# A change to a kernel

A Trainium2 kernel in raw Bass. Each change is traced through the code before it is run; then its result is given, and at the end why.

## The inputs

From the reference program:

~~~python
kernel_name = 'mk_adaln_ffn_d1_seqx_r8_3508ba'
_drawn_inputs = setup_inputs
def setup_inputs(seed: int=0):
    np.random.seed(seed)
    _w = jnp.asarray
    def _rec_inputs():
        import jax
        import jax.numpy as jnp
        _rk = jax.random.key(seed)
        x = -7.109e-05 + 0.9999 * jax.random.normal(jax.random.fold_in(_rk, 1), (32, 32, 256), jnp.float32)
        _lenS = 32 - jax.random.randint(jax.random.fold_in(_rk, 7), (32,), 0, max(1, 32 // 4) + 1, jnp.int32)
        _lenS2 = 32 - jax.random.randint(jax.random.fold_in(_rk, 8), (32,), 0, max(1, 32 // 4) + 1, jnp.int32)
        itok_B_1_198 = jax.random.randint(jax.random.fold_in(_rk, 11), (32,), 1, 199, jnp.int32)
        return (x, itok_B_1_198)
    x, itok_B_1_198 = _rec_inputs()
    def _L0_cond_setup():
        import jax, jax.numpy as jnp
        import numpy as np
        B, C, T = (128, 32, 256)
        S, D = (200, 32)
        key = jax.random.key(seed)
        k1, k2, k3 = jax.random.split(key, 3)
        x = jax.random.normal(k1, (B, C, T), dtype=jnp.float32)
        conditions = jax.random.randint(k2, (B,), 0, S, dtype=jnp.int64)
        weights = jax.random.normal(k3, (S, C, D), dtype=jnp.float32) / jnp.sqrt(jnp.float32(C))
        return {'x': x, 'conditions': conditions, 'weights': weights}
    _L0_cond_all = _L0_cond_setup()
    _L0_cond_in = {k: v for k, v in _L0_cond_all.items() if k in ('weights',)}
    del _L0_cond_all
    def _L0_ffn_setup():
        import jax, jax.numpy as jnp
        import numpy as np
        TOP_K = 4
        key = jax.random.key(seed)
        ks = jax.random.split(key, 8)
        B, S, D, E, H, HS = (2, 256, 256, 16, 128, 512)
        scaled = lambda k, shape, fan: jax.random.normal(k, shape, jnp.float32) * fan ** (-0.5)
        return {'x': jax.random.normal(ks[0], (B, S, D), jnp.float32), 'w_router': scaled(ks[1], (D, E), D), 'we1': scaled(ks[2], (E, D, H), D), 'we3': scaled(ks[3], (E, D, H), D), 'we2': scaled(ks[4], (E, H, D), H), 'ws1': scaled(ks[5], (D, HS), D), 'ws3': scaled(ks[6], (D, HS), D), 'ws2': scaled(ks[7], (HS, D), HS)}
    _L0_ffn_all = _L0_ffn_setup()
    _L0_ffn_in = {k: v for k, v in _L0_ffn_all.items() if k in ('w_router', 'we1', 'we3', 'we2', 'ws1', 'ws3', 'ws2')}
    del _L0_ffn_all
    return {'x': x, 'itok_B_1_198': itok_B_1_198, 'L0_cond_weights': _L0_cond_in['weights'], 'L0_ffn_w_router': _L0_ffn_in['w_router'], 'L0_ffn_we1': _L0_ffn_in['we1'], 'L0_ffn_we3': _L0_ffn_in['we3'], 'L0_ffn_we2': _L0_ffn_in['we2'], 'L0_ffn_ws1': _L0_ffn_in['ws1'], 'L0_ffn_ws3': _L0_ffn_in['ws3'], 'L0_ffn_ws2': _L0_ffn_in['ws2']}
def setup_inputs(seed=0):
    import zlib
    import numpy as np
    out = dict(_drawn_inputs(seed))
    spreads = {}
    factors = {}
    for name, (base, spread) in spreads.items():
        noise = np.random.default_rng([zlib.crc32(name.encode()), seed]).standard_normal(out[name].shape)
        drawn = base * np.exp(spread * noise) if base else spread * noise
        out[name] = jnp.asarray(drawn.astype(out[name].dtype))
    for name, factor in factors.items():
        out[name] = (out[name] * factor).astype(out[name].dtype)
    return out
~~~

## The kernel

This version passes the check below. Parts that the changes do not touch are left out, as marked.

~~~python
from contextlib import ExitStack
import numpy as np
import concourse.bass as bass
from concourse import mybir
ALU = mybir.AluOpType
ACT = mybir.ActivationFunctionType
AX = mybir.AxisListType
F32 = mybir.dt.float32
BF16 = mybir.dt.bfloat16
F32R = mybir.dt.float32r
I32 = mybir.dt.int32
U32 = mybir.dt.uint32
P = 128
TOP_K = 4
def adaln_ffn(nc, x, itok, cond_w, w_router, we1, we3, we2, ws1, ws3, ws2, out):
    B, C, D = x.shape
    E, _, H = we1.shape
    HS = ws1.shape[1]
    T = B * C
    KD = D // P
    TT = T // P
    Q = P // C
    HALF = T // 2
    TH = HALF // P
    NSH = HS // H
    WC = 2 * KD * H + D
    FRONT = 2
    STEPS = 2 * FRONT
    LAST_STEP = 2 * NSH
    UNITS = FRONT + E
    RAW = 4
    TK = TT * TOP_K
    TILES = T * TOP_K // P
    ITEMS = TILES + E - 1
    PAIRS = (ITEMS + 1) // 2
    ITEMS_UP = 2 * PAIRS
    RESULTS = T * TOP_K
    RING = 3
    LAG = 2
    SRING = 4
    WARM = 8
    ITEM_LOW = 7
    LATE = 3
    RAW_PLACE = [2, 3, 4, 5, 6, 7, 0, 1, 8]
    HI_ROWS = [2, 3]
    HI_G = [[4, 5], [6, 7], [8, 9], [10, 11, 12, 13, 14]]
    LO_STEP = [[], [2, 3], [4, 5], [6, 7, 8, 9, 10, 11, 12, 13, 14]]
    SPLIT = {0: UNITS - 3, 1: UNITS - 2, 2: UNITS - 1, 6: UNITS, 12: UNITS + 1}
    FREED = [T // P - 1, 2 * T // P]
    PE_TILES = [5, 6, 7]
    BACK_ORDER = [0, 1, 5, 2, 6, 3, 7, 4]
    LATE_ITEM = {UNITS - LATE + i: T // P * (TOP_K - LATE + i) for i in range(LATE)}
    assert C * C == T and NSH == RAW and NSH == 2 * FRONT and E % RAW == 0 and H == P and D == 2 * H and HALF == 512 and TH == 4 and TK == TILES
    with ExitStack() as ctx:
        def sb(name, shape, dt=F32):
            return ctx.enter_context(nc.sbuf_tensor(name, shape, dt))
        def sem(name):
            return ctx.enter_context(nc.semaphore(name))
        cond_of = nc.dram_tensor("cond_of", [B, C * C], F32).ap()
        y_of = nc.dram_tensor("y_of", [T, D], F32).ap()
        sent = nc.dram_tensor("sent", [RESULTS, D], F32).ap()
        result = nc.dram_tensor("result", [RESULTS, D], F32).ap()
# ... lines 63 to 69 left out
        store_t = sb("store_t", [P, E + TILES, D])
        wr = sb("wr", [P, KD, E])
        wr_pair = sb("wr_pair", [P, KD, 2, E], F32R)
        ident = sb("ident", [P, P])
# ... lines 74 to 85 left out
        top_d = sb("top_d", [P, TT, TOP_K])
        top_e = sb("top_e", [P, TT, TOP_K])
        top_w = sb("top_w", [P, TT, TOP_K])
        top_s = sb("top_s", [P, TT])
        top_r = sb("top_r", [P, TT])
        count_i = sb("count_i", [P, TILES], I32)
        count_r = sb("count_r", [P, P], BF16)
        part_i = sb("part_i", [P, 1], I32)
        part = sb("part", [P, 1])
# ... lines 95 to 116 left out
        parts = sb("parts", [P, 4, E])
# ... lines 118 to 121 left out
        below = sb("below", [P, ITEMS_UP])
        valid = sb("valid", [P, ITEMS_UP])
        item_e_i = sb("item_e_i", [1, PAIRS + 1, 4], I32)
        item_t_i = sb("item_t_i", [1, ITEMS_UP], I32)
        merged = store_t
        xs = store_t[:, E:E + TILES, :]
        pick = store_t[:, E - 1, :].bitcast(BF16).rearrange("p (t k e) -> p t k e", k=TOP_K, e=E)
        def early(first, tiles):
            return xs[:, first:first + tiles, :].rearrange("p t d -> p (t d)")
# ... lines 131 to 142 left out
            "p (m n) -> p m n", m=4)
        raw_late = store_t[:, 0:15, :].rearrange("p (k a) d -> p k (a d)", k=5)
        xt = w_raw[:, 2:4, :].rearrange("p k n -> p (k n)").rearrange("p (r i d) -> p r i d", i=2, d=D)
        diag = xs[:, TILES // 2:TILES // 2 + 2 * len(PE_TILES), :].rearrange("p t (k c) -> p (t k) c", c=P).rearrange(
            "p (n k) c -> p n k c", k=TOP_K)
        back_in = w_lo[:, :, :].rearrange("p e n -> p (e n)")[:, E * WC - TT * TOP_K * D:E * WC].bitcast(F32).rearrange(
            "p (t k d) -> p t k d", t=TT, k=TOP_K)
        gate_ps = [ctx.enter_context(nc.psum_tensor(f"gate_ps{h}", [P, HALF], F32)) for h in range(2)]
        up_ps = [ctx.enter_context(nc.psum_tensor(f"up_ps{h}", [P, HALF], F32)) for h in range(2)]
        down_ps = [[ctx.enter_context(nc.psum_tensor(f"down_ps{h}{j}", [P, HALF], F32)) for j in range(2)]
# ... lines 153 to 155 left out
        lg_ps = down_ps[1][1]
        rank_ps = down_ps[1][1]
        dest_ps = down_ps[1][0][:, 0:3 * TILES].rearrange("p (m j) -> p m j", m=3)
        item_ps = up_ps[0][:, 0:4 * ITEMS_UP].rearrange("p (m n) -> p m n", m=4)
        row_ps = [down_ps[0][0], down_ps[0][1], gate_ps[1], up_ps[1]]
        xt_ps, gu_ps, out_ps = ([b[:, :].rearrange("p (i d) -> p i d", i=2) for b in banks] for banks in (gate_ps, up_ps, down_ps[1]))
        gt_ps = [b[:, 0:2 * P].rearrange("p (i d) -> p i d", i=2) for b in down_ps[0]]
# ... lines 163 to 169 left out
        cond_kept = sem("cond_kept")
        cond_in = sem("cond_in")
# ... lines 172 to 174 left out
        zeroed = sem("zeroed")
# ... lines 176 to 198 left out
        items_out = sem("items_out")
        items_done = sem("items_done")
# ... lines 201 to 203 left out
        dve_lo = sem("dve_lo")
# ... lines 205 to 207 left out
        g_done = sem("g_done")
# ... lines 209 to 211 left out
        added = sem("added")
# ... lines 213 to 225 left out
        t_merged = sem("t_merged")
        result_out = [sem(f"result_out{r}") for r in range(SRING)]
        diag_done = sem("diag_done")
# ... lines 229 to 231 left out
        weight_done = sem("weight_done")
        back = [sem(f"back{t}") for t in range(TT)]
        combined = [sem(f"combined{t}") for t in range(TT)]
# ... lines 235 to 240 left out
        def w_slot(n):
            return E - FRONT + n if n < FRONT else (n - FRONT) % E
        def raw_slot(n):
            return RAW_PLACE[n % 9]
        def raw(n):
            if n >= UNITS:
                return w_raw[:, n - UNITS, :]
            k = raw_slot(n)
            return w_raw[:, k, :] if k < RAW else raw_late[:, k - RAW, :]
        def raw_uses(n):
            return n // 9 + 1
        def high_of(n):
            return w_hi[:, w_slot(n), :]
        def low_of(n):
            return w_lo[:, w_slot(n), :]
        def shared_unit(u):
            return u if u < FRONT else UNITS + u - FRONT
        def w13(w, m, k):
            at = (k * 2 + m) * H
            return w[:, at:at + H]
        def w2(w):
            return w[:, 2 * KD * H:WC]
        def of(w, e, a, b):
            return w[:, bass.ds(e, 1), a:b].rearrange("p a n -> p (a n)")
        def spread(v, n):
            return v.rearrange("p (a b) -> p a b", b=1).to_broadcast((v.shape[0], v.shape[1], n))
        def repeat(v, n):
            return v.rearrange("p (b a) -> p b a", b=1).to_broadcast((v.shape[0], n, v.shape[1]))
        def pair_at(i, d):
            return i - d if 0 <= i - d < PAIRS else None
        def halves(n):
            return 1 if ITEMS % 2 and n == PAIRS - 1 else 2
        def combine(dve, t):
            dve.wait_ge(back[t], 16)
            for k in range(TOP_K):
                if k:
                    dve.wait_ge(combined[t], k)
                dve.scalar_tensor_tensor(out=acc[:, t, :], in0=back_in[:, t, k, :], scalar=top_w[:, t, k:k + 1], in1=acc[:, t, :],
                                         op0=ALU.mult, op1=ALU.add).then_inc(combined[t], 1)
        def store(eng, t):
            if t not in PE_TILES:
                eng.wait_ge(combined[t], TOP_K)
            eng.wait_ge(added, 5 + t // 2)
            eng.dma_start(out_tiles[:, t, :], acc[:, t, :]).then_inc(out_done, 16)
        block = ctx.enter_context(nc.Block())
        @block.sync
        def _(sp):
            for q in range(2):
                sp.dma_start(itok_rows[q * B:(q + 1) * B, :], itok.rearrange("(b a) -> b a", a=1)).then_inc(itok_in, 16)
            for h in range(2):
                sp.dma_start(acc[:, TH * h:TH * h + TH, :], x_tiles[:, TH * h:TH * h + TH, :]).then_inc(x_in[h], 16)
            def load(n):
                if n < FRONT or n >= UNITS:
                    u = n if n < FRONT else n - UNITS + FRONT
                    s1, s3 = (w.rearrange("(k p) (s h) -> s p k h", p=P, h=H)[u] for w in (ws1, ws3))
                    s2 = ws2[u * H:(u + 1) * H, :]
                else:
                    s1, s3 = (w.rearrange("e (k p) h -> e p k h", p=P)[n - FRONT] for w in (we1, we3))
                    s2 = we2[n - FRONT]
                landed = last_in[n - UNITS] if n >= UNITS else w_in[raw_slot(n)]
                for m, s in enumerate((s1, s3)):
                    dst = raw(n)[:, 0:2 * KD * H].rearrange("p (k m h) -> p k m h", k=KD, m=2)[:, :, m, :]
                    sp.dma_start(dst, s).then_inc(landed, 16)
                sp.dma_start(raw(n)[:, 2 * KD * H:WC], s2).then_inc(landed, 16)
            sp.wait_ge(cond_kept, 64)
            load(0)
            sp.wait_ge(cond_in, 16 * Q)
            for n in range(1, UNITS):
                if n >= 9:
                    sp.wait_ge(dve_lo, n - 9 + 1)
                load(n)
            def copy_pair(n):
                registers = [sp.alloc_register(f"tile{n}_{i}") for i in range(2)]
                sp.load(registers, item_t_i[0:1, 2 * n:2 * n + 2])
                tiles = [sp.snap(r, donate=True, min_val=0, max_val=TILES - 1) for r in registers]
                if n >= RING:
                    sp.wait_ge(t_turned, n - RING + 1)
                for i in range(2):
                    j = 2 * n + i
                    if j < TILES:
                        sp.wait_ge(tile_in[j % TT], 16 * (j // TT + 1))
                    sp.dma_start(xt[:, n % RING, i, :], xs[:, bass.ds(tiles[i], 1), :].rearrange("p a d -> p (a d)")).then_inc(xt_in[n % RING], 16)
            sp.wait_ge(items_done, 4)
            sp.wait_ge(dve_lo, 11)
            for n in range(PAIRS):
                copy_pair(n)
                if n == RING:
                    sp.wait_ge(dve_lo, UNITS - 1)
                    for u in range(UNITS, UNITS + NSH - FRONT):
                        load(u)
            for r in range(SRING):
                sp.wait_ge(result_out[r], 16 * (TILES // SRING))
            for t in BACK_ORDER:
                src = result.rearrange("(t p k) d -> t p (k d)", p=P, k=TOP_K)[t]
                sp.dma_start(back_in[:, t, :, :].rearrange("p k d -> p (k d)"), src).then_inc(back[t], 16)
        @block.gpsimd
        def _(pool):
# ... lines 338 to 369 left out
        def _(act):
# ... lines 371 to 380 left out
            def high(n):
                if n >= UNITS:
                    act.wait_ge(last_in[n - UNITS], 48)
                    act.wait_ge(t_down, FREED[n - UNITS] // 2 + 1)
                else:
                    act.wait_ge(w_in[raw_slot(n)], 48 * raw_uses(n))
                    if n >= E:
                        act.wait_ge(down_done, 2 * (n - E + 1))
                act.activation(high_of(n), raw(n), ACT.Copy).then_inc(act_hi, 1)
# ... lines 390 to 413 left out
            def shared_silu(s):
                h = s % 2
                act.wait_ge(gate_done, s + 1)
                if s >= 2:
                    act.wait_ge(g_done, s - 1)
                if s == 1:
                    act.wait_ge(slot_done, 1)
                act.activation(sil[:, h, :], gate_ps[h][:, :], ACT.Silu).then_inc(silu_done, 1)
            def shared_high(s):
                h = s % 2
                act.wait_ge(g_done, s + 1)
                if s >= 2:
                    act.wait_ge(down_done, s - 1)
                act.activation(g_hi[:, h, :], g[:, h, :], ACT.Copy).then_inc(g_hi_done, 1)
            for s in range(STEPS):
# ... lines 429 to 439 left out
                for n in HI_G[s]:
                    high(n)
            def zero(j):
                act.activation(merged[:, j, :], part[:, 0:1].to_broadcast((P, D)), ACT.Copy, scale=0.0).then_inc(t_zero, 1)
            act.wait_ge(zeroed, 2)
            act.wait_ge(dve_lo, UNITS - LATE)
            zero(0)
            for i in range(PAIRS + LAG):
                if (n := pair_at(i, 2)) is not None:
                    b, m = n % 2, halves(n)
                    act.wait_ge(t_g_turned, n + 1)
                    act.activation(tg[0][:, b, 0:m, :], gt_ps[b][:, 0:m, :], ACT.Copy).then_inc(t_g_hi, 1)
                if (n := pair_at(i, 0)) is not None:
                    b, m = n % 2, halves(n)
# ... lines 454 to 456 left out
                    b, m = n % 2, halves(n)
                    act.wait_ge(t_gate_up, n + 1)
                    act.activation(t_sil[:, b, 0:m, :], gu_ps[b][:, 0:m, 0:H], ACT.Silu).then_inc(t_silu, 1)
                for j in range(2 * i + 1, min(2 * i + 3, TILES)):
                    if j == 12:
                        act.wait_ge(dve_lo, UNITS)
                    zero(j)
                if i in SPLIT:
                    high(SPLIT[i])
            for s in range(STEPS, LAST_STEP):
                shared_silu(s)
                shared_high(s)
            for t in range(TT):
# ... lines 470 to 472 left out
        def _(dve):
# ... lines 474 to 484 left out
            def step(ins):
                done[0] += 1
                ins.then_inc(route, 1)
            def chain(ins):
                step(ins)
                dve.wait_ge(route, done[0])
# ... lines 491 to 494 left out
            def low(n):
                dve.wait_ge(act_hi, n + 1)
                dve.tensor_tensor(low_of(n), raw(n), high_of(n).bitcast(F32), ALU.subtract).then_inc(dve_lo, 1)
# ... lines 498 to 503 left out
            def gated(s):
                h = s % 2
                dve.wait_ge(silu_done, s + 1)
                dve.wait_ge(up_done, s + 1)
                if s >= 2:
                    dve.wait_ge(g_hi_done, s - 1)
                    dve.wait_ge(g_lo_done, s - 1)
                dve.tensor_tensor(g[:, h, :], sil[:, h, :], up_ps[h][:, :], ALU.mult).then_inc(g_done, 1)
            def gated_low(s):
                h = s % 2
                dve.wait_ge(g_hi_done, s + 1)
                if s >= 2:
                    dve.wait_ge(down_done, s - 1)
                dve.tensor_tensor(g_lo[:, h, :], g[:, h, :], g_hi[:, h, :].bitcast(F32), ALU.subtract).then_inc(g_lo_done, 1)
# ... lines 518 to 551 left out
            def item_bounds():
                chain(dve.tensor_copy(span_i[:, 0, :], base_e[:, :]))
                chain(dve.tensor_scalar(span_i[:, 1, :], end_e[:, :], float(P - 1), None, ALU.add))
                chain(dve.tensor_scalar(span_i[:, :, :], span_i[:, :, :], P.bit_length() - 1, None, ALU.logical_shift_right))
                chain(dve.tensor_tensor(spanned[:, :], span_i[:, 1, :], span_i[:, 0, :], ALU.subtract))
                chain(dve.scalar_tensor_tensor(out=sums[:, 1, :], in0=count, scalar=1.0, in1=spanned[:, :], op0=ALU.min, op1=ALU.mult))
                chain(dve.tensor_tensor_scan(end_i[:, :], ones_e[:, :], sums[:, 1, :], 0.0, ALU.mult, ALU.add))
                chain(dve.tensor_tensor(base_i[:, :], end_i[:, :], sums[:, 1, :], ALU.subtract))
            def item_rows():
                step(dve.tensor_scalar(ended[:, :], end_i[:, :], part[:, 0:1], None, ALU.is_le))
                chain(dve.tensor_scalar(begun[:, :], base_i[:, :], part[:, 0:1], None, ALU.is_le))
                step(dve.tensor_tensor(parts[:, 0:3, :], repeat(ended[:, :], 3), sums[:, :, :], ALU.mult))
                chain(dve.tensor_tensor(parts[:, 3, :], begun[:, :], count, ALU.mult))
                chain(dve.tensor_reduce(found[:, :], parts[:, :, :], AX.X, ALU.add))
                chain(dve.tensor_copy(first_i[:, :], found[:, 2:3]))
                chain(dve.tensor_scalar(first_i[:, :], first_i[:, :], P.bit_length() - 1, None, ALU.logical_shift_right))
                chain(dve.tensor_tensor(first_t[:, :], first_i[:, :], found[:, 1:2], ALU.subtract))
                chain(dve.tensor_scalar(first_t[:, :], first_t[:, :], part[:, 0:1], float(TILES - 1), ALU.add, ALU.min))
                step(dve.tensor_scalar(about[:, 0:1], found[:, 0:1], float(E - 1), None, ALU.min))
                step(dve.tensor_copy(about[:, 1:2], first_t[:, :]))
                chain(dve.scalar_tensor_tensor(out=about[:, 2:4], in0=first_t[:, 0:1].to_broadcast((P, 2)), scalar=-float(P), in1=found[:, 2:4],
                                               op0=ALU.mult, op1=ALU.add))
                dve.tensor_tensor(spread_items, repeat(ident[0:ITEMS_UP, 0:ITEMS_UP], 4), spread(about[0:ITEMS_UP, :], ITEMS_UP),
                                  ALU.mult).then_inc(item_table, 1)
            def rows_hot(c):
                r = slice(TT * c, TT * c + TT)
                dve.tensor_tensor(row_hot[:, r, :], repeat(count_r[:, :], TT), spread(row_f[:, r], P), ALU.is_equal).then_inc(row_hot_done, 1)
# ... lines 579 to 588 left out
            chain(dve.reciprocal(top_r[:, :], top_s[:, :]))
            dve.scalar_tensor_tensor(out=top_w[:, :, :], in0=top_e[:, :, :], scalar=TOP_K / (TOP_K + 1.0),
                                     in1=spread(top_r[:, :], TOP_K), op0=ALU.mult, op1=ALU.mult).then_inc(weight_done, 1)
            dve.wait_ge(inverted, 1)
            chain(dve.tensor_copy(token_f[:, :], dest_ps[:, 0, :]))
            chain(dve.tensor_tensor(token_f[:, :], token_f[:, :], dest_ps[:, 1, :], ALU.add))
            dve.tensor_copy(token_i[:, :], token_f[:, :]).then_inc(token_done, 1)
            dve.scalar_tensor_tensor(out=back_i[:, :], in0=token_f[:, :], scalar=float(TOP_K), in1=dest_ps[:, 2, :],
                                     op0=ALU.mult, op1=ALU.add).then_inc(back_done, 1)
            gated_low(1)
            for n in LO_STEP[1]:
                low(n)
            for s in range(2, STEPS):
                gated(s)
                gated_low(s)
                for n in LO_STEP[s]:
                    low(n)
                    if n == ITEM_LOW:
                        dve.wait_ge(items_out, 1)
                        dve.wait_ge(zeroed, 2)
                        pair_e = item_ps[0:1, 0, :].rearrange("p (n i) -> p n i", i=2)
                        dve.tensor_copy(item_e_i[:, 0:PAIRS, 0:2], pair_e).then_inc(items_done, 1)
                        dve.tensor_copy(item_e_i[:, 1:PAIRS + 1, 2:4], pair_e).then_inc(items_done, 1)
                        dve.tensor_copy(item_t_i[:, :], item_ps[0:1, 1, :]).then_inc(items_done, 1)
                        chain(dve.tensor_scalar(below[:, :], item_ps[:, 3, :], part[:, 0:1], None, ALU.is_gt))
                        dve.scalar_tensor_tensor(out=valid[:, :], in0=item_ps[:, 2, :], scalar=part[:, 0:1], in1=below[:, :],
                                                 op0=ALU.is_le, op1=ALU.mult).then_inc(items_done, 1)
            def add_shared(h, steps):
                dve.wait_ge(down_done, steps)
                for j in range(2):
                    t = TH * h + 2 * j
                    if steps > STEPS:
                        for u in (t, t + 1):
                            if u not in PE_TILES:
                                dve.wait_ge(combined[u], TOP_K)
                    dve.scalar_tensor_tensor(out=acc[:, t:t + 2, :], in0=down_ps[h][j][:, :].rearrange("p (i d) -> p i d", i=2),
                                             scalar=1.0 / (TOP_K + 1), in1=acc[:, t:t + 2, :], op0=ALU.mult, op1=ALU.add).then_inc(added, 1)
            registers = [dve.alloc_register(f"merge{n}") for n in range(ITEMS_UP)]
            dve.wait_ge(items_done, 4)
            dve.load(registers[0:ITEMS_UP // 2], item_t_i[0:1, 0:ITEMS_UP // 2])
            dve.load(registers[ITEMS_UP // 2:ITEMS_UP], item_t_i[0:1, ITEMS_UP // 2:ITEMS_UP])
            tiles = [dve.snap(r, donate=True, min_val=0, max_val=TILES - 1) for r in registers]
            for i in range(PAIRS + LAG):
                if (n := pair_at(i, 2)) is not None:
                    b, m = n % 2, halves(n)
# ... lines 634 to 638 left out
                    dve.wait_ge(t_x_hi, n + 1)
                    dve.tensor_tensor(tx[1][b][:, 0:m, :], xt_ps[b][:, 0:m, :], tx[0][b][:, 0:m, :].bitcast(F32),
                                      ALU.subtract).then_inc(t_x_lo, 1)
                if (n := pair_at(i, 1)) is not None:
                    b, m = n % 2, halves(n)
                    dve.wait_ge(t_silu, n + 1)
                    dve.tensor_tensor(t_gated[:, b, 0:m, :], t_sil[:, b, 0:m, :], gu_ps[b][:, 0:m, H:2 * H], ALU.mult).then_inc(t_g, 1)
                if i < 2:
                    add_shared(i, STEPS - 1 + i)
                if i in SPLIT:
                    low(SPLIT[i])
                if (n := pair_at(i, 2)) is not None:
                    dve.wait_ge(t_down, n + 1)
                    for h in range(halves(n)):
# ... lines 653 to 657 left out
                        dve.scalar_tensor_tensor(out=into, in0=out_ps[n % 2][:, h, :], scalar=valid[:, it:it + 1], in1=into,
                                                 op0=ALU.mult, op1=ALU.add).then_inc(t_merged, 1)
            for s in range(STEPS, LAST_STEP):
                gated(s)
                gated_low(s)
                if s == STEPS + 1:
                    dve.wait_ge(weight_done, 1)
                    for i, t in enumerate(PE_TILES):
                        for k in range(TOP_K):
                            dve.tensor_scalar(diag[:, i, k, :], ident[:, :], top_w[:, t, k:k + 1], TOP_K + 1.0, ALU.mult, ALU.mult).then_inc(diag_done, 1)
                if s >= STEPS + 2:
                    combine(dve, s - STEPS - 2)
            for t in range(LAST_STEP - STEPS - 2, TH):
                combine(dve, t)
            add_shared(0, LAST_STEP - 1)
            for t in range(TH, TT):
                if t not in PE_TILES:
                    combine(dve, t)
            dve.wait_ge(summed, 1)
            add_shared(1, LAST_STEP)
        @block.tensor
        def _(pe):
# ... lines 680 to 702 left out
            def token_rows(j):
                for i in range(2):
                    last = pe.matmul(row_ps[j][:, i * D:(i + 1) * D], cond_bd[:, 2 * j + i, :], acc[:, 2 * j + i, :], start=True, stop=True)
                last.then_inc(row_done, 1)
# ... lines 707 to 714 left out
            def ranks():
                pe.wait_ge(mask_done, 1)
                m = mask[:, :, :].rearrange("p t e -> p (t e)")
                pe.matmul(rank_ps[:, 0:TT * E], tri[:, :], m, start=True, stop=False, skip_group_check=True)
                for t in range(TT):
                    n = TT - t
                    last = pe.matmul(rank_ps[:, (t + 1) * E:(TT + 1) * E].rearrange("p (n e) -> p n e", e=E), ones[:, :],
                                     repeat(mask[:, t, :], n), start=False, stop=(t == TT - 1), skip_group_check=True)
                last.then_inc(rank_done, 1)
            def choices():
                pe.wait_ge(dest_hot_done, 1 + TOP_K + TT)
                for n in range(TK):
                    if n % TT == 0:
                        pe.wait_ge(row_hot_done, n // TT + 1)
                    last = pe.matmul(dest_ps.rearrange("p m j -> p (m j)"), row_hot[:, n, :], dest_hot[:, n, :, :].rearrange("p m j -> p (m j)"),
                                     start=(n == 0), stop=(n == TK - 1))
                last.then_inc(inverted, 1)
            def item_rows():
                pe.wait_ge(item_table, 1)
                pe.matmul(item_ps.rearrange("p m n -> p (m n)"), ones_f[:, :], spread_items.rearrange("p m n -> p (m n)"),
                          start=True, stop=True).then_inc(items_out, 1)
            def gate_up(s, m):
                h, u = s % 2, shared_unit(s // 2)
                ps, free, ready = [(gate_ps, silu_done, gate_done), (up_ps, g_done, up_done)][m]
                if s >= 2:
                    pe.wait_ge(free, s - 1)
                n = 0
                for kd in range(KD):
                    for a, b in [(high_of(u), y_hi), (high_of(u), y_lo), (low_of(u), y_hi)]:
                        last = pe.matmul(ps[h][:, :], w13(a, m, kd), b[:, kd, h * HALF:(h + 1) * HALF],
                                         start=(n == 0), stop=(n == 3 * KD - 1))
                        n += 1
                last.then_inc(ready, 1)
            def down(s):
                h, u = s % 2, shared_unit(s // 2)
                pe.wait_ge(g_hi_done, s + 1)
                pe.wait_ge(g_lo_done, s + 1)
                if s == 1:
                    pe.wait_ge(back_done, 1)
                for j in range(2):
                    for i in range(2):
                        c = (2 * j + i) * P
                        for m, (a, b) in enumerate([(g_hi, high_of(u)), (g_hi, low_of(u)), (g_lo, high_of(u))]):
                            last = pe.matmul(down_ps[h][j][:, i * D:(i + 1) * D], a[:, h, c:c + P], w2(b),
                                             start=(s % STEPS < 2 and m == 0 and i == 0), stop=(s % STEPS >= 2 and m == 2), skip_group_check=True)
                last.then_inc(down_done, 1)
            pe.wait_ge(row_out, 4)
            ranks()
# ... lines 763 to 766 left out
                if s == 1:
                    down(0)
            choices()
            gate_up(3, 0)
            gate_up(3, 1)
            down(1)
            down(2)
            pe.wait_ge(g_done, STEPS - 1)
            item_rows()
            down(STEPS - 1)
            def load_experts(at):
                registers = [pe.alloc_register(f"expert{at}_{i}") for i in range(4)]
                pe.load(registers, item_e_i[0:1, at, :])
                return [pe.snap(r, donate=True, min_val=0, max_val=E - 1) for r in registers]
            pe.wait_ge(items_done, 4)
            pe.wait_ge(g_done, STEPS)
            for i in range(PAIRS + LAG):
# ... lines 784 to 817 left out
                if (n := pair_at(i, 2)) is not None:
                    b = n % 2
                    if n == PAIRS - 1:
                        pe.wait_ge(dve_lo, UNITS + 1)
                        gate_up(STEPS + 1, 0)
                    pe.wait_ge(t_g_lo, n + 1)
                    if n >= 2:
                        pe.wait_ge(t_merged, 2 * (n - 1))
                    else:
                        pe.wait_ge(added, 4)
                    for h in range(halves(n)):
                        for m, (a, w) in enumerate([(0, w_hi), (1, w_hi), (0, w_lo)]):
                            last = pe.matmul(out_ps[b][:, h, :], tg[a][:, b, h, :], of(w, experts[2 + h], 2 * KD * H, WC),
                                             start=(m == 0), stop=(m == 2))
                    last.then_inc(t_down, 1)
                    if n == PAIRS - 2:
                        pe.wait_ge(dve_lo, UNITS + 1)
                        gate_up(STEPS, 0)
                        gate_up(STEPS, 1)
            gate_up(STEPS + 1, 1)
            down(STEPS)
            for s in range(STEPS + 2, LAST_STEP):
                pe.wait_ge(dve_lo, UNITS + 2)
                gate_up(s, 0)
                gate_up(s, 1)
                if s == STEPS + 2:
                    pe.wait_ge(t_merged, ITEMS)
                down(s - 1)
            down(LAST_STEP - 1)
            for i, t in enumerate(PE_TILES):
                at = down_ps[1][(t - TH) // 2][:, (t % 2) * D:(t % 2 + 1) * D]
                pe.wait_ge(diag_done, TOP_K * (i + 1))
                pe.wait_ge(back[t], 16)
                for k in range(TOP_K):
# ... lines 852 to 854 left out
_INS = ["x", "itok_B_1_198", "L0_cond_weights", "L0_ffn_w_router", "L0_ffn_we1", "L0_ffn_we3", "L0_ffn_we2",
        "L0_ffn_ws1", "L0_ffn_ws3", "L0_ffn_ws2"]
def kernel(**inputs):
    import concourse.bacc as bacc
    from concourse.bass_utils import run_bass_kernel_spmd
    nc = bacc.Bacc("TRN2", target_bir_lowering=False, num_devices=1)
    arrays, args = {}, []
    for name in _INS:
        a = np.ascontiguousarray(inputs[name])
        arrays[f"in_{name}"] = a
        args.append(nc.dram_tensor(f"in_{name}", a.shape, mybir.dt.from_np(a.dtype), kind="ExternalInput").ap())
    out = nc.dram_tensor("out", inputs["x"].shape, F32, kind="ExternalOutput").ap()
    adaln_ffn(nc, *args, out)
    return run_bass_kernel_spmd(nc, [arrays], core_ids=[0]).results[0]["out"]
~~~

## The check

Each version is built for the chip and then run in the instruction-level simulator with its race detector on. The run must end, and the outputs must be finite and agree with the reference within bounds. A version can fail by a data race, a semaphore race, a deadlock, NaN or inf, wrong values, a read of memory that it has not written, or a refusal by the build. The simulator fills memory that was never written with NaN and refuses most reads of bytes that still belong to an earlier tile.

## Change 1, to the kernel above

~~~diff
--- before.py
+++ after.py
@@ -24,7 +24,7 @@
     TH = HALF // P
     NSH = HS // H
     WC = 2 * KD * H + D
-    FRONT = 2
+    FRONT = 3
     STEPS = 2 * FRONT
     LAST_STEP = 2 * NSH
     UNITS = FRONT + E
@@ -39,18 +39,20 @@
     LAG = 2
     SRING = 4
     WARM = 8
-    ITEM_LOW = 7
+    DIAG_ROUND = 17
     LATE = 3
-    RAW_PLACE = [2, 3, 4, 5, 6, 7, 0, 1, 8]
+    RAW_PLACE = [0, 1, 8, 4, 5, 6, 7]
     HI_ROWS = [2, 3]
-    HI_G = [[4, 5], [6, 7], [8, 9], [10, 11, 12, 13, 14]]
-    LO_STEP = [[], [2, 3], [4, 5], [6, 7, 8, 9, 10, 11, 12, 13, 14]]
-    SPLIT = {0: UNITS - 3, 1: UNITS - 2, 2: UNITS - 1, 6: UNITS, 12: UNITS + 1}
+    HI_G = [[4], [5, 6], [7, 8], [9, 10], [11, 12], [13, 14, 15]]
+    LO_STEP = [[], [2, 3], [4, 5], [6, 7], [8, 9, 10], [11, 12, 13, 14, 15]]
+    SPLIT = {3: UNITS - 3, 4: UNITS - 2, 5: UNITS - 1, 12: UNITS}
     FREED = [T // P - 1, 2 * T // P]
-    PE_TILES = [5, 6, 7]
-    BACK_ORDER = [0, 1, 5, 2, 6, 3, 7, 4]
+    PE_TILES = [4, 5, 6, 7]
+    BACK_ORDER = [0, 4, 1, 5, 2, 6, 3, 7]
+    LOAD_BEHIND = {0: [(UNITS - 3, 0), (UNITS - 3, 1), (UNITS - 3, 2)], 1: [(UNITS - 2, 0), (UNITS - 2, 1), (UNITS - 2, 2)],
+                   2: [(UNITS - 1, 0), (UNITS - 1, 1), (UNITS - 1, 2)], 8: [(UNITS, 0)], 9: [(UNITS, 1)], 10: [(UNITS, 2)]}
     LATE_ITEM = {UNITS - LATE + i: T // P * (TOP_K - LATE + i) for i in range(LATE)}
-    assert C * C == T and NSH == RAW and NSH == 2 * FRONT and E % RAW == 0 and H == P and D == 2 * H and HALF == 512 and TH == 4 and TK == TILES
+    assert C * C == T and NSH == RAW and FRONT >= 2 and E % RAW == 0 and H == P and D == 2 * H and HALF == 512 and TH == 4 and TK == TILES
     with ExitStack() as ctx:
         def sb(name, shape, dt=F32):
             return ctx.enter_context(nc.sbuf_tensor(name, shape, dt))
@@ -86,6 +88,7 @@
         top_d = sb("top_d", [P, TT, TOP_K])
         top_e = sb("top_e", [P, TT, TOP_K])
         top_w = sb("top_w", [P, TT, TOP_K])
+        top_w5 = sb("top_w5", [P, TT, TOP_K])
         top_s = sb("top_s", [P, TT])
         top_r = sb("top_r", [P, TT])
         count_i = sb("count_i", [P, TILES], I32)
@@ -143,8 +146,7 @@
             "p (m n) -> p m n", m=4)
         raw_late = store_t[:, 0:15, :].rearrange("p (k a) d -> p k (a d)", k=5)
         xt = w_raw[:, 2:4, :].rearrange("p k n -> p (k n)").rearrange("p (r i d) -> p r i d", i=2, d=D)
-        diag = xs[:, TILES // 2:TILES // 2 + 2 * len(PE_TILES), :].rearrange("p t (k c) -> p (t k) c", c=P).rearrange(
-            "p (n k) c -> p n k c", k=TOP_K)
+        diag = xs[:, E:E + 2 * len(PE_TILES), :].rearrange("p t (k c) -> p (t k) c", c=P).rearrange("p (n k) c -> p n k c", k=TOP_K)
         back_in = w_lo[:, :, :].rearrange("p e n -> p (e n)")[:, E * WC - TT * TOP_K * D:E * WC].bitcast(F32).rearrange(
             "p (t k d) -> p t k d", t=TT, k=TOP_K)
         gate_ps = [ctx.enter_context(nc.psum_tensor(f"gate_ps{h}", [P, HALF], F32)) for h in range(2)]
@@ -156,7 +158,7 @@
         lg_ps = down_ps[1][1]
         rank_ps = down_ps[1][1]
         dest_ps = down_ps[1][0][:, 0:3 * TILES].rearrange("p (m j) -> p m j", m=3)
-        item_ps = up_ps[0][:, 0:4 * ITEMS_UP].rearrange("p (m n) -> p m n", m=4)
+        item_ps = down_ps[1][1][:, 0:4 * ITEMS_UP].rearrange("p (m n) -> p m n", m=4)
         row_ps = [down_ps[0][0], down_ps[0][1], gate_ps[1], up_ps[1]]
         xt_ps, gu_ps, out_ps = ([b[:, :].rearrange("p (i d) -> p i d", i=2) for b in banks] for banks in (gate_ps, up_ps, down_ps[1]))
         gt_ps = [b[:, 0:2 * P].rearrange("p (i d) -> p i d", i=2) for b in down_ps[0]]
@@ -241,14 +243,14 @@
         def w_slot(n):
             return E - FRONT + n if n < FRONT else (n - FRONT) % E
         def raw_slot(n):
-            return RAW_PLACE[n % 9]
+            return RAW_PLACE[(n - 2) % 7] if n >= 2 else 2 + n
         def raw(n):
             if n >= UNITS:
                 return w_raw[:, n - UNITS, :]
             k = raw_slot(n)
             return w_raw[:, k, :] if k < RAW else raw_late[:, k - RAW, :]
         def raw_uses(n):
-            return n // 9 + 1
+            return (n - 2) // 7 + 1 if n >= 2 else 1
         def high_of(n):
             return w_hi[:, w_slot(n), :]
         def low_of(n):
@@ -272,6 +274,7 @@
             return 1 if ITEMS % 2 and n == PAIRS - 1 else 2
         def combine(dve, t):
             dve.wait_ge(back[t], 16)
+            dve.wait_ge(added, 5 + t // 2)
             for k in range(TOP_K):
                 if k:
                     dve.wait_ge(combined[t], k)
@@ -280,7 +283,8 @@
         def store(eng, t):
             if t not in PE_TILES:
                 eng.wait_ge(combined[t], TOP_K)
-            eng.wait_ge(added, 5 + t // 2)
+            else:
+                eng.wait_ge(added, 5 + t // 2)
             eng.dma_start(out_tiles[:, t, :], acc[:, t, :]).then_inc(out_done, 16)
         block = ctx.enter_context(nc.Block())
         @block.sync
@@ -289,7 +293,7 @@
                 sp.dma_start(itok_rows[q * B:(q + 1) * B, :], itok.rearrange("(b a) -> b a", a=1)).then_inc(itok_in, 16)
             for h in range(2):
                 sp.dma_start(acc[:, TH * h:TH * h + TH, :], x_tiles[:, TH * h:TH * h + TH, :]).then_inc(x_in[h], 16)
-            def load(n):
+            def load(n, parts=range(3)):
                 if n < FRONT or n >= UNITS:
                     u = n if n < FRONT else n - UNITS + FRONT
                     s1, s3 = (w.rearrange("(k p) (s h) -> s p k h", p=P, h=H)[u] for w in (ws1, ws3))
@@ -298,17 +302,16 @@
                     s1, s3 = (w.rearrange("e (k p) h -> e p k h", p=P)[n - FRONT] for w in (we1, we3))
                     s2 = we2[n - FRONT]
                 landed = last_in[n - UNITS] if n >= UNITS else w_in[raw_slot(n)]
-                for m, s in enumerate((s1, s3)):
-                    dst = raw(n)[:, 0:2 * KD * H].rearrange("p (k m h) -> p k m h", k=KD, m=2)[:, :, m, :]
-                    sp.dma_start(dst, s).then_inc(landed, 16)
-                sp.dma_start(raw(n)[:, 2 * KD * H:WC], s2).then_inc(landed, 16)
-            sp.wait_ge(cond_kept, 64)
-            load(0)
-            sp.wait_ge(cond_in, 16 * Q)
-            for n in range(1, UNITS):
-                if n >= 9:
-                    sp.wait_ge(dve_lo, n - 9 + 1)
-                load(n)
+                if n >= UNITS:
+                    sp.wait_ge(dve_lo, UNITS - LATE + 1 + n - UNITS)
+                elif n >= 9:
+                    sp.wait_ge(dve_lo, n - 7 + 1)
+                for m in parts:
+                    if m < 2:
+                        dst = raw(n)[:, 0:2 * KD * H].rearrange("p (k m h) -> p k m h", k=KD, m=2)[:, :, m, :]
+                        sp.dma_start(dst, (s1, s3)[m]).then_inc(landed, 16)
+                    else:
+                        sp.dma_start(raw(n)[:, 2 * KD * H:WC], s2).then_inc(landed, 16)
             def copy_pair(n):
                 registers = [sp.alloc_register(f"tile{n}_{i}") for i in range(2)]
                 sp.load(registers, item_t_i[0:1, 2 * n:2 * n + 2])
@@ -320,14 +323,20 @@
                     if j < TILES:
                         sp.wait_ge(tile_in[j % TT], 16 * (j // TT + 1))
                     sp.dma_start(xt[:, n % RING, i, :], xs[:, bass.ds(tiles[i], 1), :].rearrange("p a d -> p (a d)")).then_inc(xt_in[n % RING], 16)
-            sp.wait_ge(items_done, 4)
-            sp.wait_ge(dve_lo, 11)
+            sp.wait_ge(cond_kept, 64)
+            load(0)
+            sp.wait_ge(cond_in, 16 * Q)
+            for n in range(1, UNITS - LATE):
+                if n == UNITS - LATE - 2:
+                    sp.wait_ge(items_done, 4)
+                    sp.wait_ge(dve_lo, 2)
+                    copy_pair(0)
+                load(n)
             for n in range(PAIRS):
-                copy_pair(n)
-                if n == RING:
-                    sp.wait_ge(dve_lo, UNITS - 1)
-                    for u in range(UNITS, UNITS + NSH - FRONT):
-                        load(u)
+                if n:
+                    copy_pair(n)
+                for u, part in LOAD_BEHIND.get(n, []):
+                    load(u, [part])
             for r in range(SRING):
                 sp.wait_ge(result_out[r], 16 * (TILES // SRING))
             for t in BACK_ORDER:
@@ -441,9 +450,6 @@
                     high(n)
             def zero(j):
                 act.activation(merged[:, j, :], part[:, 0:1].to_broadcast((P, D)), ACT.Copy, scale=0.0).then_inc(t_zero, 1)
-            act.wait_ge(zeroed, 2)
-            act.wait_ge(dve_lo, UNITS - LATE)
-            zero(0)
             for i in range(PAIRS + LAG):
                 if (n := pair_at(i, 2)) is not None:
                     b, m = n % 2, halves(n)
@@ -457,12 +463,20 @@
                     b, m = n % 2, halves(n)
                     act.wait_ge(t_gate_up, n + 1)
                     act.activation(t_sil[:, b, 0:m, :], gu_ps[b][:, 0:m, 0:H], ACT.Silu).then_inc(t_silu, 1)
-                for j in range(2 * i + 1, min(2 * i + 3, TILES)):
+                if i == 0:
+                    act.wait_ge(dve_lo, UNITS - LATE)
+                    zero(0)
+                for j in range(max(2 * i - 1, 1), min(2 * i + 1, TILES)):
                     if j == 12:
                         act.wait_ge(dve_lo, UNITS)
                     zero(j)
                 if i in SPLIT:
                     high(SPLIT[i])
+                if i >= DIAG_ROUND and i - DIAG_ROUND < len(PE_TILES):
+                    t = PE_TILES[i - DIAG_ROUND]
+                    act.wait_ge(weight_done, 2)
+                    for k in range(TOP_K):
+                        act.activation(diag[:, i - DIAG_ROUND, k, :], ident[:, :], ACT.Copy, scale=top_w5[:, t, k:k + 1]).then_inc(diag_done, 1)
             for s in range(STEPS, LAST_STEP):
                 shared_silu(s)
                 shared_high(s)
@@ -589,12 +603,23 @@
             chain(dve.reciprocal(top_r[:, :], top_s[:, :]))
             dve.scalar_tensor_tensor(out=top_w[:, :, :], in0=top_e[:, :, :], scalar=TOP_K / (TOP_K + 1.0),
                                      in1=spread(top_r[:, :], TOP_K), op0=ALU.mult, op1=ALU.mult).then_inc(weight_done, 1)
+            dve.scalar_tensor_tensor(out=top_w5[:, :, :], in0=top_e[:, :, :], scalar=float(TOP_K),
+                                     in1=spread(top_r[:, :], TOP_K), op0=ALU.mult, op1=ALU.mult).then_inc(weight_done, 1)
             dve.wait_ge(inverted, 1)
             chain(dve.tensor_copy(token_f[:, :], dest_ps[:, 0, :]))
             chain(dve.tensor_tensor(token_f[:, :], token_f[:, :], dest_ps[:, 1, :], ALU.add))
             dve.tensor_copy(token_i[:, :], token_f[:, :]).then_inc(token_done, 1)
             dve.scalar_tensor_tensor(out=back_i[:, :], in0=token_f[:, :], scalar=float(TOP_K), in1=dest_ps[:, 2, :],
                                      op0=ALU.mult, op1=ALU.add).then_inc(back_done, 1)
+            dve.wait_ge(items_out, 1)
+            dve.wait_ge(zeroed, 2)
+            pair_e = item_ps[0:1, 0, :].rearrange("p (n i) -> p n i", i=2)
+            dve.tensor_copy(item_t_i[:, :], item_ps[0:1, 1, :]).then_inc(items_done, 1)
+            dve.tensor_copy(item_e_i[:, 0:PAIRS, 0:2], pair_e).then_inc(items_done, 1)
+            dve.tensor_copy(item_e_i[:, 1:PAIRS + 1, 2:4], pair_e).then_inc(items_done, 1)
+            chain(dve.tensor_scalar(below[:, :], item_ps[:, 3, :], part[:, 0:1], None, ALU.is_gt))
+            dve.scalar_tensor_tensor(out=valid[:, :], in0=item_ps[:, 2, :], scalar=part[:, 0:1], in1=below[:, :],
+                                     op0=ALU.is_le, op1=ALU.mult).then_inc(items_done, 1)
             gated_low(1)
             for n in LO_STEP[1]:
                 low(n)
@@ -603,31 +628,13 @@
                 gated_low(s)
                 for n in LO_STEP[s]:
                     low(n)
-                    if n == ITEM_LOW:
-                        dve.wait_ge(items_out, 1)
-                        dve.wait_ge(zeroed, 2)
-                        pair_e = item_ps[0:1, 0, :].rearrange("p (n i) -> p n i", i=2)
-                        dve.tensor_copy(item_e_i[:, 0:PAIRS, 0:2], pair_e).then_inc(items_done, 1)
-                        dve.tensor_copy(item_e_i[:, 1:PAIRS + 1, 2:4], pair_e).then_inc(items_done, 1)
-                        dve.tensor_copy(item_t_i[:, :], item_ps[0:1, 1, :]).then_inc(items_done, 1)
-                        chain(dve.tensor_scalar(below[:, :], item_ps[:, 3, :], part[:, 0:1], None, ALU.is_gt))
-                        dve.scalar_tensor_tensor(out=valid[:, :], in0=item_ps[:, 2, :], scalar=part[:, 0:1], in1=below[:, :],
-                                                 op0=ALU.is_le, op1=ALU.mult).then_inc(items_done, 1)
             def add_shared(h, steps):
                 dve.wait_ge(down_done, steps)
                 for j in range(2):
                     t = TH * h + 2 * j
-                    if steps > STEPS:
-                        for u in (t, t + 1):
-                            if u not in PE_TILES:
-                                dve.wait_ge(combined[u], TOP_K)
                     dve.scalar_tensor_tensor(out=acc[:, t:t + 2, :], in0=down_ps[h][j][:, :].rearrange("p (i d) -> p i d", i=2),
                                              scalar=1.0 / (TOP_K + 1), in1=acc[:, t:t + 2, :], op0=ALU.mult, op1=ALU.add).then_inc(added, 1)
-            registers = [dve.alloc_register(f"merge{n}") for n in range(ITEMS_UP)]
-            dve.wait_ge(items_done, 4)
-            dve.load(registers[0:ITEMS_UP // 2], item_t_i[0:1, 0:ITEMS_UP // 2])
-            dve.load(registers[ITEMS_UP // 2:ITEMS_UP], item_t_i[0:1, ITEMS_UP // 2:ITEMS_UP])
-            tiles = [dve.snap(r, donate=True, min_val=0, max_val=TILES - 1) for r in registers]
+            tiles = []
             for i in range(PAIRS + LAG):
                 if (n := pair_at(i, 2)) is not None:
                     b, m = n % 2, halves(n)
@@ -639,6 +646,12 @@
                     dve.wait_ge(t_x_hi, n + 1)
                     dve.tensor_tensor(tx[1][b][:, 0:m, :], xt_ps[b][:, 0:m, :], tx[0][b][:, 0:m, :].bitcast(F32),
                                       ALU.subtract).then_inc(t_x_lo, 1)
+                if i == 0:
+                    registers = [dve.alloc_register(f"merge{n}") for n in range(ITEMS_UP)]
+                    dve.wait_ge(items_done, 4)
+                    dve.load(registers[0:ITEMS_UP // 2], item_t_i[0:1, 0:ITEMS_UP // 2])
+                    dve.load(registers[ITEMS_UP // 2:ITEMS_UP], item_t_i[0:1, ITEMS_UP // 2:ITEMS_UP])
+                    tiles += [dve.snap(r, donate=True, min_val=0, max_val=TILES - 1) for r in registers]
                 if (n := pair_at(i, 1)) is not None:
                     b, m = n % 2, halves(n)
                     dve.wait_ge(t_silu, n + 1)
@@ -660,17 +673,8 @@
             for s in range(STEPS, LAST_STEP):
                 gated(s)
                 gated_low(s)
-                if s == STEPS + 1:
-                    dve.wait_ge(weight_done, 1)
-                    for i, t in enumerate(PE_TILES):
-                        for k in range(TOP_K):
-                            dve.tensor_scalar(diag[:, i, k, :], ident[:, :], top_w[:, t, k:k + 1], TOP_K + 1.0, ALU.mult, ALU.mult).then_inc(diag_done, 1)
-                if s >= STEPS + 2:
-                    combine(dve, s - STEPS - 2)
-            for t in range(LAST_STEP - STEPS - 2, TH):
-                combine(dve, t)
             add_shared(0, LAST_STEP - 1)
-            for t in range(TH, TT):
+            for t in range(TT):
                 if t not in PE_TILES:
                     combine(dve, t)
             dve.wait_ge(summed, 1)
@@ -751,12 +755,13 @@
                 pe.wait_ge(g_lo_done, s + 1)
                 if s == 1:
                     pe.wait_ge(back_done, 1)
+                    pe.wait_ge(items_done, 4)
                 for j in range(2):
                     for i in range(2):
                         c = (2 * j + i) * P
                         for m, (a, b) in enumerate([(g_hi, high_of(u)), (g_hi, low_of(u)), (g_lo, high_of(u))]):
                             last = pe.matmul(down_ps[h][j][:, i * D:(i + 1) * D], a[:, h, c:c + P], w2(b),
-                                             start=(s % STEPS < 2 and m == 0 and i == 0), stop=(s % STEPS >= 2 and m == 2), skip_group_check=True)
+                                             start=(s in (0, 1, STEPS, STEPS + 1) and m == 0 and i == 0), stop=(s in (STEPS - 2, STEPS - 1, LAST_STEP - 2, LAST_STEP - 1) and m == 2), skip_group_check=True)
                 last.then_inc(down_done, 1)
             pe.wait_ge(row_out, 4)
             ranks()
@@ -767,12 +772,16 @@
                 if s == 1:
                     down(0)
             choices()
+            item_rows()
             gate_up(3, 0)
             gate_up(3, 1)
             down(1)
             down(2)
-            pe.wait_ge(g_done, STEPS - 1)
-            item_rows()
+            for s in range(4, STEPS):
+                pe.wait_ge(dve_lo, s // 2 + 1)
+                gate_up(s, 0)
+                gate_up(s, 1)
+                down(s - 1)
             down(STEPS - 1)
             def load_experts(at):
                 registers = [pe.alloc_register(f"expert{at}_{i}") for i in range(4)]
@@ -819,7 +828,7 @@
                     b = n % 2
                     if n == PAIRS - 1:
                         pe.wait_ge(dve_lo, UNITS + 1)
-                        gate_up(STEPS + 1, 0)
+                        gate_up(STEPS, 0)
                     pe.wait_ge(t_g_lo, n + 1)
                     if n >= 2:
                         pe.wait_ge(t_merged, 2 * (n - 1))
@@ -830,10 +839,8 @@
                             last = pe.matmul(out_ps[b][:, h, :], tg[a][:, b, h, :], of(w, experts[2 + h], 2 * KD * H, WC),
                                              start=(m == 0), stop=(m == 2))
                     last.then_inc(t_down, 1)
-                    if n == PAIRS - 2:
-                        pe.wait_ge(dve_lo, UNITS + 1)
-                        gate_up(STEPS, 0)
-                        gate_up(STEPS, 1)
+            gate_up(STEPS, 1)
+            gate_up(STEPS + 1, 0)
             gate_up(STEPS + 1, 1)
             down(STEPS)
             for s in range(STEPS + 2, LAST_STEP):
@@ -843,6 +850,8 @@
                 if s == STEPS + 2:
                     pe.wait_ge(t_merged, ITEMS)
                 down(s - 1)
+            if LAST_STEP == STEPS + 2:
+                pe.wait_ge(t_merged, ITEMS)
             down(LAST_STEP - 1)
             for i, t in enumerate(PE_TILES):
                 at = down_ps[1][(t - TH) // 2][:, (t % 2) * D:(t % 2 + 1) * D]
~~~

### Trace

1. The diff, in order.
   - Constants: FRONT=3, so STEPS=6, LAST_STEP=8, UNITS=19. RAW_PLACE, HI_G, LO_STEP, SPLIT, PE_TILES, BACK_ORDER and LOAD_BEHIND change. The assert loosens.
   - `top_w5` is new (128 bytes per partition). `diag` grows to xs tiles 16..23. `item_ps` moves from up_ps[0] to down_ps[1][1].
   - `raw_slot` and `raw_uses` use period 7. `combine` gains an `added` wait; `store` waits `added` only for PE tiles.
   - sync: `load` takes parts and carries its own waits; `copy_pair(0)` precedes load(14).
   - scalar: the zeroing shifts by one round, the `zeroed` wait goes, diag building is added.
   - vector: item tables are written early, register loads move, the diag block and the `combined` waits of `add_shared` go.
   - tensor: `item_rows` moves, steps 4 and 5 are added, down's start/stop sets change, the tail is reordered.

2. Raw slots. n=0,1 take slots 2,3; n=2..8 take 0,1,8,4,5,6,7; n=9..15 repeat these; n=16,17,18 take 0,1,8. Units 0..8 still cover the same nine slots, with no wait between load(1) and load(8) in either version, so no new unguarded target appears. Is slot reuse guarded? load(9) waits `dve_lo` 3, which is low(2), the previous user of slot 0. load(18) waits 12, low(11), the previous user of slot 8. Each low waits `act_hi`, so both readers are covered. `raw_uses` gives 1, 2, 3 for n=2, 9, 16, matching 48, 96, 144.

3. load(19) writes w_raw[0]. It waits `dve_lo` 17, low(16), the last reader. `xt` is w_raw slots 2 and 3, 1536 elements, exactly 3·2·256. Only units 0 and 1 lived there, and `sp.wait_ge(dve_lo, 2)` covers them.

4. Weight slots. Units 0,1,2 sit in 13,14,15; units 3..18 in 0..15; unit 19 in 0. high(16), high(17), high(18) wait `down_done` 2, 4, 6, after the pairs of downs of units 0, 1, 2. high(19) waits t_down 4. Expert 0 has at most 1024 rows, hence items 0..7 and pair 3. That holds. `back_in` covers words 4096..12287 of `w_lo`, slots 5 to 15; unit 19 uses words 0..767, disjoint.

5. Late experts. Expert 13 cannot begin before item 8 (pair 4), 14 before item 16, 15 before item 24. The splits are issued in rounds 3, 4, 5, whose needs are pairs already started. high(16) follows t_gate_up 4 and low(16) follows t_silu 3. Nothing there needs pair 4.

6. Loading cycle? high(13) needs load(13), which needs low(6) in step 3. high(14) at step 5 needs copy_pair(0) and low(7). high(15) needs low(8) in step 4. All earlier than step 5. copy_pair(0) needs `items_done` 4 and the gathered tiles. The gpsimd gather code is left out, so nothing is concluded from it.

7. Item tables. Tensor runs choices, item_rows, gate_up(3), down(1). DVE waits `inverted`, makes `back_done`, waits `items_out`, and makes four `items_done` increments. down(1) waits both `back_done` and `items_done` 4 before writing down_ps[1][0] and [1][1]. Could the matmul into `item_ps` overtake the reads of `rank_ps` in that bank? choices waits dest_hot_done, derived from the ranks. DVE meanwhile reads down_ps[1][0], another bank, so no collision. 4·48=192 columns fit. down(1) starts with start=True at i=0 in each bank, clearing bits left by the item matmul.

8. Accumulation. Even steps 0,2,4 start at 0 and stop at 4; odd ones start at 1 and stop at 5. Steps 6 and 7 both start and stop. add_shared(0,5) and add_shared(1,6) read after down(4) and down(5). Added becomes 4, which the first `out_ps` use waits for.

9. Steps 4 and 5. gate_up(4) uses unit 2 and waits `dve_lo` 3. Its up part waits g_done 3, its gate part silu_done 3. down(3) needs gated_low(3), which needs down_done 2. gated_low(4) needs down_done 3 from down(3). No cycle. The head of the tensor step loop is left out; gate_up(3) following it fits steps 0..2.

10. Zeroing. Round i now writes 2i-1 and 2i; round 16 writes 31. Tiles 0..11 need units 12..15, given by `dve_lo` 16; tile 12 waits 19, with low(18) issued in round 5 and this wait in round 6. Merged 16+k is xs k, last needed by item k+15. In round i, k is at most 2i-16, item 2i-1, and t_gate_up i+1 has passed. Merge of round i touches tiles up to 2i-3; after scalar's round i-1 the count is 2i-1, so the needed 2i-2 exists.

11. diag. Round 17 overwrites xs 16,17, last copied for item 32 (pair 16). Round 18: item 34, pair 17. Round 20: xs 22,23, item 38, pair 19. Each round has passed t_gate_up i+1, so the copies have landed and been used. Padding items clamp to tile 31. merged ends at store_t[31], below store_t[32]. The operand is Copy with a [128,1] scale in SBUF; the Trainium skill on ScalarE lists scale as a per-partition pointer operand. The factor 4·e·r equals 5 times top_w.

12. The removed `dve.wait_ge(weight_done, 1)`: is top_w still ordered before combine? Scalar waits weight_done 2 in round 17 and later raises silu_done 7; gated(6) waits that, before any combine. Closed by that chain. In the same way `zeroed` reaches scalar through items_done, tensor and t_gate_up.

13. Tail. gate_up(6,0) writes gate_ps[0], last holding pair 22, already turned and split. gate_up(6,1) and gate_up(7,·) follow t_g_lo 24, so both up banks are read. down(6) writes down_ps[0] after t_g_lo 24. range(8,8) is empty, and the added `pe.wait_ge(t_merged, ITEMS)` guards down(7) on the `out_ps` banks.

14. Final sums. add_shared(0,7) lifts added to 6. combine(0), (1) wait 5, combine(2), (3) wait 6. Tiles 4..7 come from diag matmuls, then `summed`, then added 7 and 8, which the stores of 4,5 and 6,7 wait for. Stores of 0..3 wait combined 4, itself after added.

15. Weighing: no fault stands in the printed lines. The riskiest new access is the diag write over gathered tiles in round 17, closed by `act.wait_ge(t_gate_up, n + 1)`. Doubt remains in gpsimd's unseen order before the gathers. The forecast is a pass.

Verdict before the run: it passes the check (chance of passing: 79 in 100).

### Result

The version passed the check. It also gave the right result on a Trainium2 chip.

## Why change 1 passed

A near version failed with a data race:

~~~text
RaceCondition: Single-core race (core 0)
READ(store_t) without proper synchronization with prior op WRITE(store_t) which is Activation instruction #154, but this READ is only synchronized with Activation instructions through #153. The current op is SDMA packets on SWDGE queue 0 (qPoolDynamic) engines 0,1,2,3,4,5,6,7,8,9,10,11,12,13,14,15 (#49 on engine 0).
Prior Instruction I-1200 : ACT Activation wait:S[weight_done]>=2 out=[dt.float32@store_t_set+4096:[[12288, 128], [1, 128]]] in=[dt.float32@ident_set:[[128, 128], [1, 128]], 0, dt.float32@top_w5_set+16:[[32, 128], [1, 1]], 0] func=ActivationFunctionType.Copy  update:S[diag_done]++1
[cut]
~~~

From that version to this one:

~~~diff
--- before.py
+++ after.py
@@ -147,5 +147,5 @@
         raw_late = store_t[:, 0:15, :].rearrange("p (k a) d -> p k (a d)", k=5)
         xt = w_raw[:, 2:4, :].rearrange("p k n -> p (k n)").rearrange("p (r i d) -> p r i d", i=2, d=D)
-        diag = xs[:, 0:2 * len(PE_TILES), :].rearrange("p t (k c) -> p (t k) c", c=P).rearrange("p (n k) c -> p n k c", k=TOP_K)
+        diag = xs[:, E:E + 2 * len(PE_TILES), :].rearrange("p t (k c) -> p (t k) c", c=P).rearrange("p (n k) c -> p n k c", k=TOP_K)
         back_in = w_lo[:, :, :].rearrange("p e n -> p (e n)")[:, E * WC - TT * TOP_K * D:E * WC].bitcast(F32).rearrange(
             "p (t k d) -> p t k d", t=TT, k=TOP_K)
~~~

The easiest place to break is where `diag` now sits and when it is written. Scalar builds it inside the pair loop from `DIAG_ROUND = 17`, while results are still being merged and sent.

`merged` is `store_t` and uses tiles 0 to 31; `xs` starts at tile 16. The line `diag = xs[:, E:E + 2 * len(PE_TILES), :]` puts `diag` on `store_t` tiles 32 to 39, above every merged tile.

The near version used `xs[:, 0:2 * len(PE_TILES), :]`, tiles 16 to 23, which are also merged results. Its message shows this. The scalar write lands at `store_t_set+4096`, which is 16·256, with scale `top_w5_set+16`, so it is the first `diag` block, tile 4, k 0. An SDMA read on `qPoolDynamic` is ordered only after scalar instruction #153, and this write is #154. The reader is likely the sending of a merged tile; its code is left out.

The new place must still be free of gathered rows. Tiles xs 16 and 17 are last copied for item 32, pair 16, and round 17 has passed `act.wait_ge(t_gate_up, n + 1)`. The line that sets `n` there is left out. It is likely `pair_at(i, 1)`, as in vector's wait for `t_silu`, so the value is 17, which already covers pair 16. Rounds 18 to 20 keep the same margin.

The rule, that a write must be ordered with another access to the same bytes, comes from the message; the overlap comes from the code.

The trace in hindsight. The forecast was right. Step 11 decided it: it places `diag` above `merged` ("merged ends at store_t[31], below store_t[32]") and bounds the last gathered read; step 15 repeats only the second half.

Step 9 is false in "gated_low(4) needs down_done 3 from down(3)". The third `down_done` increment is from `down(2)`; `down(3)` gives the fourth. `down(2)` is issued before step 4, so the absence of a cycle stands.

Steps 5, 10 and 11 take scalar's `t_gate_up` wait in round i as i+1 (4 in round 3). The line that sets `n` is left out, and vector's use of `t_silu` under `pair_at(i, 1)` points to i, one less. The bounds in steps 10 and 11 need only i, and step 5 needs nothing from pair 4, so their conclusions stand. Step 12's path for `zeroed` through `t_gate_up` then does not cover `zero(0)` in round 0. The wait for `dve_lo` 16 does, since vector passes `dve.wait_ge(zeroed, 2)` before `low(15)`.

Steps 6, 7 and 9 leaned on left-out gpsimd, rank-reading and loop-head lines. The pass settles, for the simulator, the doubt about gpsimd's order before the gathers; the separate chip run gave the right result.

To carry over. When scratch is aliased onto a buffer with several views and its write is moved earlier, add up its tiles in the base buffer and check every view that covers them for the last reader, outgoing DMAs included.
